# A change to a kernel

A Trainium2 kernel in raw Bass. Each change is traced through the code before it is run; then its result is given, and at the end why.

## The inputs

The reference program's inputs, by name, type and shape:

~~~text
L0_attn_a_X: float32 [4, 512, 128]
L0_attn_a_W_Q: float32 [128, 128]
L0_attn_a_W_K: float32 [128, 128]
L0_attn_a_W_V: float32 [128, 128]
L0_attn_b_time_maa_x: float32 [128]
L0_attn_b_time_maa: float32 [4, 1, 1, 128]
L0_attn_b_maa_w1: float32 [128, 128]
L0_attn_b_maa_w2: float32 [4, 32, 128]
L0_attn_b_decay_w1: float32 [64, 128]
L0_attn_b_decay_w2: float32 [64, 128]
L0_attn_b_aaa_w1: float32 [16, 128]
L0_attn_b_aaa_w2: float32 [16, 128]
L0_attn_b_kkk_w1: float32 [16, 128]
L0_attn_b_kkk_w2: float32 [16, 128]
L0_attn_b_gate_w1: float32 [128, 128]
L0_attn_b_gate_w2: float32 [128, 128]
L0_attn_b_ma_w1: float32 [16, 128]
L0_attn_b_ma_w2: float32 [16, 128]
L0_attn_b_mk_w1: float32 [16, 128]
L0_attn_b_mk_w2: float32 [16, 128]
L0_attn_b_time_decay: float32 [128]
L0_attn_b_time_faaaa: float32 [128]
L0_attn_b_time_aaaaa: float32 [128]
L0_attn_b_time_misc_a: float32 [128]
L0_attn_b_time_misc_k: float32 [128]
L0_attn_b_Wr: float32 [128, 128]
L0_attn_b_Wk: float32 [128, 128]
L0_attn_b_Wv: float32 [128, 128]
L0_attn_b_Wo: float32 [128, 128]
L0_attn_b_ln_w: float32 [128]
L0_attn_b_ln_b: float32 [128]
L0_ffn_Wqkv: float32 [6, 128, 3072]
L0_ffn_q_scale: float32 [6, 64]
L0_ffn_k_scale: float32 [6, 64]
L0_ffn_Wo: float32 [6, 1024, 128]
L0_ffn_ln_g: float32 [6, 128]
L0_ffn_ln_b: float32 [6, 128]
L0_ffn_W1: float32 [6, 128, 682]
L0_ffn_b1: float32 [6, 682]
L0_ffn_W2: float32 [6, 341, 128]
L0_ffn_b2: float32 [6, 128]
~~~

## The kernel

This version passes the check below. Parts that the changes do not touch are left out, as marked.

~~~python
from collections import namedtuple
from contextlib import ExitStack
import numpy as np
import concourse.bass as bass
from concourse import mybir
F32 = mybir.dt.float32
I32 = mybir.dt.int32
ALU = mybir.AluOpType
ACT = mybir.ActivationFunctionType
AX = mybir.AxisListType
P = 128
DIM = 128
BATCH, SEQ = 4, 512
EPS = 1e-5
LOWEST = -3.0e38
DEPTH, HEADS, HD, WINDOW = 6, 16, 64, 32
INNER = HEADS * HD
# ... lines 18 to 24 stand in the diff
def retention(nc, shared, ins, x_dram, tables, scales):
    x, ident = shared["x"], shared["ident"]
    with ExitStack() as ctx:
        def sb(name, shape):
            return ctx.enter_context(nc.sbuf_tensor("ret_" + name, shape, F32))
        def sem(name):
            return ctx.enter_context(nc.semaphore("ret_" + name))
# ... lines 32 to 36 left out
        mhalf = sb("mhalf", [P, 4])
        stats = sb("stats", [P, 16, 6])
        meanvar = sb("meanvar", [P, 16, 2])
        rstd = sb("rstd", [P, 16])
# ... lines 41 to 44 left out
        k_t = sb("k_t", [P, 2, SEQ])
# ... lines 46 to 55 left out
        consts_set, stats_set, var_set, rstd_set = sem("consts_set"), sem("stats_set"), sem("var_set"), sem("rstd_set")
# ... lines 57 to 61 left out
        pe_pt, pt_set, pe_o, x_set = sem("pe_pt"), sem("pt_set"), sem("pe_o"), sem("x_set")
        block = ctx.enter_context(nc.Block())
# ... lines 64 to 66 left out
        def _(sp):
            load_x(sp, 0)
            sp.dma_start(ident[:, :], tables["ident"]).then_inc(w_in, 16)
            sp.dma_start(w[:, :, :], ins["table_ret_w"]).then_inc(w_in, 16)
            sp.dma_start(xpos[:, :, :], ins["table_xpos"]).then_inc(xpos_in, 16)
            for b in range(1, BATCH):
                load_x(sp, b)
            sp.dma_start(decay[:, :], ins["table_decay"]).then_inc(decay_in, 16)
            sp.dma_start(base[:, :, :, :], tables["rot"]).then_inc(rest_in, 16)
            for n in range(2):
                sp.dma_start(qk_scale[:, n, :, :], scales[n].partition_broadcast(P)).then_inc(rest_in, 16)
            sp.dma_start(shared["mask"][:, :], tables["mask"]).then_inc(rest_in, 16)
            sp.wait_ge(rest_in, 64)
        @block.tensor
        def _(pe):
            def turn_in(b):
                pe.wait_ge(xn_set, b + 1)
                if b:
                    pe.wait_ge(rotated, 4 * b - 1)
                for T in range(4):
                    last = pe.transpose(banks[0][:, T * P:(T + 1) * P], x_n[:, b % 2, T, :], ident[:, :])
                last.then_inc(pe_x, 1)
# ... lines 89 to 121 left out
            def weigh(n):
                pe.wait_ge(pt_set, n + 1)
                pe.wait_ge(v_set, n // 4 + 1)
                if n:
                    pe.wait_ge(x_set, n)
# ... lines 127 to 155 left out
        def _(act):
            def keep_x(b):
                act.wait_ge(pe_x, b + 1)
                if b > 1:
                    act.wait_ge(pe_v, b - 1)
                act.copy(x_t[:, b % 2, :], banks[0][:, :]).then_inc(xt_set, 1)
            def keep_v(b):
                act.wait_ge(pe_v, b + 1)
                if b > 1:
                    act.wait_ge(pe_o, 4 * (b - 1))
                act.copy(v[:, b % 2, :, :], banks[2][:, :].rearrange("p (t d) -> p t d", t=4)).then_inc(v_set, 1)
            act.preload_act_table_set(TABLE)
            keep_x(0)
            keep_v(0)
            for n in range(RET_TILES + 1):
                b, i = n // 4 + 1, n % 4
                if n:
                    act.wait_ge(pe_pt, n)
                    if n > 2:
                        act.wait_ge(pe_o, n - 2)
                    act.copy(p_t[:, (n - 1) % 2, :], banks[5 + (n - 1) % 2][:, :]).then_inc(pt_set, 1)
                if n < RET_TILES:
                    act.wait_ge(max_set, n + 1)
                    if n >= 2:
                        act.wait_ge(prob_set, n - 1)
                    act.activation(e[:, n % 2, :], banks[3 + n % 2][:, :], ACT.Exp, bias=neg_max[:, n:n + 1],
                                   accum_out=row_sum[:, n:n + 1]).then_inc(e_set, 1)
                if b < BATCH and i == 0:
                    keep_x(b)
                if b < BATCH and i == 3:
                    keep_v(b)
        @block.vector
        def _(dve):
            def statistics(b):
                dve.wait_ge(x_in[b], 16)
                for T in range(4):
# ... lines 192 to 194 left out
                    dve.bn_aggr(meanvar[:, n, :], stats[:, n, :]).then_inc(stats_set, 1)
            def normed(b):
                dve.wait_ge(rstd_set, b + 1)
                if b > 1:
                    dve.wait_ge(pe_x, b - 1)
                for T in range(4):
                    n = 4 * b + T
                    last = dve.tensor_scalar(x_n[:, b % 2, T, :], x[:, n, :], meanvar[:, n, 0:1], rstd[:, n:n + 1],
                                             ALU.subtract, ALU.mult)
                last.then_inc(xn_set, 1)
# ... lines 205 to 220 left out
            def output(n):
                dve.wait_ge(pe_o, n + 1)
                dve.tensor_tensor(x[:, n, :], banks[7][:, 0:DIM], x[:, n, :], ALU.add).then_inc(x_set, 1)
            dve.memset(mhalf[:, :], -0.5).then_inc(consts_set, 1)
# ... lines 225 to 262 left out
        def _(pool):
            def inverse_std(b):
                rows = slice(4 * b, 4 * b + 4)
                pool.wait_ge(consts_set, 1)
                pool.wait_ge(stats_set, 8 * b + 8)
                pool.tensor_scalar(rstd[:, rows], meanvar[:, rows, 1], EPS, 1.0, ALU.add, ALU.mult).then_inc(var_set, 1)
                pool.wait_ge(var_set, b + 1)
                pool.tensor_tensor(rstd[:, rows], rstd[:, rows], mhalf[:, :], ALU.pow).then_inc(rstd_set, 1)
            def join(b, i, to):
                pool.wait_ge(rotated, 4 * b + i + 2)
                if b > 1:
                    pool.wait_ge(pe_s, 4 * (b - 1))
                pool.tensor_tensor(to[:, b % 2, :], turned[:, i, :], turned[:, i + 1, :], ALU.add).then_inc(joined, 1)
            inverse_std(0)
            join(0, 0, q_t)
            join(0, 2, k_t)
            for b in range(1, BATCH):
                inverse_std(b)
            for b in range(1, BATCH):
                join(b, 0, q_t)
                join(b, 2, k_t)
CHUNKS = ("k0", "q0", "k1", "q1")
PARTS = {"k0": 0, "q0": 1, "k1": 2, "q1": 3, "v0": 4, "v1": 5}
GROUPS = TILES // 4
NAMES = (
# ... lines 288 to 292 left out
    "hid0", "hid1", "hid2", "pe_down", "x_set",
) + tuple(f"{kind}_{c}" for kind in ("proj", "rotated", "squared", "summed", "roped", "united", "turned", "kept")
# ... lines 295 to 300 stand in the diff
    with ExitStack() as ctx:
        def sb(name, shape):
            return ctx.enter_context(nc.sbuf_tensor(shared["tag"] + name, shape, F32))
        def ps(name):
            return ctx.enter_context(nc.psum_tensor(shared["tag"] + name, [P, 512], F32))
# ... lines 306 to 309 left out
        vec = sb("vec", [P, 2, 9])
        center_m = sb("center_m", [P, P])
        mean_m = sb("mean_m", [P, P])
        eps = sb("eps", [P, 1])
        shift_back = sb("shift_back", [P, 1])
        mhalf = sb("mhalf", [P, 16])
        stats = sb("stats", [P, 16, 6])
        meanvar = sb("meanvar", [P, 16, 2])
        rstd = sb("rstd", [P, 16])
        xst = sb("xst", [P, BATCH, SEQ + 4])
# ... lines 320 to 329 left out
        k_t = sb("k_t", [P, PAIRS, WINDOW + SEQ])
        v_nat = sb("v_nat", [P, 2, 2, 8, HD])
        v_w = sb("v_w", [P, 2, 4, 8, HD])
        s_m = sb("s_m", [P, 2, 2, 8, 2 * WINDOW])
# ... lines 334 to 343 left out
        work = [ps(f"work{n}") for n in range(4)]
        bank_s = [ps("bank_s0"), ps("bank_s1")]
        bank_o = ctx.enter_context(nc.psum_tensor(shared["tag"] + "bank_o", [P, 2, 512], F32))
        done, passed = shared["done"], shared["passed"]
        loads = shared["loads"]
        qkv_in, wo_in, mlp_in = loads["qkv"], loads["wo"], loads["mlp"]
        v_in = [loads["v0"], loads["v1"]]
        run = shared["run"]
        tile0, group0, layer0 = run * TILES, run * GROUPS, run * DEPTH
# ... lines 353 to 359 stand in the diff
            "t_q0": (3, 3, 1, 1),
# ... lines 361 to 381 left out
        def wait(eng, name, tile):
            if isinstance(tile, int) and not 0 <= tile < TILES:
                return
            eng.wait_ge(done[name], tile + (tile0 + 1))
# ... lines 386 to 390 left out
        def wait_x(eng, group):
            if isinstance(group, int) and not -BATCH <= group < GROUPS:
                return
            eng.wait_ge(done["x_set"], group + (x0 + 1))
# ... lines 395 to 415 left out
        block = ctx.enter_context(nc.Block())
        @block.sync
        def _(sp):
# ... lines 419 to 422 left out
            def load_wo(layer):
                sp.dma_start(w_o[:, layer % 2, :, :], w["wo"][layer]).then_inc(wo_in, 16)
            def load_mlp(layer):
# ... lines 426 to 428 left out
                sp.dma_start(vec[:, half, :], w["vec"][layer]).then_inc(mlp_in, 16)
# ... lines 430 to 446 left out
            def layer_loads(layer, first, last):
                for n in range(16):
                    spread_values(layer, n)
                    if not last:
# ... lines 451 to 457 left out
                        if n == 11:
                            sp.wait_ge(mlp_in, 48 * layer + 48 * (layer0 + 1))
                            apart(sp, layer)
                            if not first:
                                sp.wait_ge(done["x_set"], 4 * layer + x0)
# ... lines 463 to 477 left out
            sp.wait_ge(consts_set, N_CONSTS * (run + 1))
# ... lines 479 to 482 left out
            sp.wait_ge(wo_in, 16 * (layer0 + DEPTH))
# ... lines 484 to 489 stand in the diff
                if not live(t):
# ... lines 491 to 506 left out
            def scores(t, T, g, part):
# ... lines 508 to 512 left out
                for hp in range(4 * part, 4 * part + 4):
                    for j in range(2):
                        rows = slice(64 * j, 64 * j + 64)
# ... lines 516 to 529 left out
            def weigh(t, T, g, j):
# ... lines 531 to 533 left out
                if j == FIRST_PV:
                    pe.wait_ge(v_in[T % 2], (2 * g.number + (tile0 // 2 + T // 2 + 1)) * 160)
# ... lines 536 to 556 left out
            def center(g, bank):
                if not live_group(g):
                    return
                wait(pe, "mid_set", 4 * g.number + 3)
                pe.matmul(bank[:, :], center_m[:, :], mshift[:, g.pair, 0:SEQ], start=True, stop=True
                          ).then_inc(done["pe_center"], 1)
            def variance(g, bank):
# ... lines 564 to 566 left out
                pe.matmul(bank[:, :], mean_m[:, :], c_sq[:, :], start=True, stop=True).then_inc(done["pe_var"], 1)
# ... lines 568 to 574 left out
            def down(g, bank):
                if not live_group(g):
                    return
                for k in range(3):
                    wait_group(pe, f"hid{k}", g)
# ... lines 580 to 585 stand in the diff
                    wait(pe, "kept_k1", N - 5)
                    project(*at(3), "q1", work[(0 + row) % 4])
                    wait(pe, "squared_k1", N - 3)
                    project(*at(5), "v1", work[(1 + row) % 4])
# ... lines 590 to 622 left out
                elif T == 1:
# ... lines 624 to 655 left out
                    wait(pe, "pt_set0", N - 6)
                    project(*at(4), "v0", work[(0 + row) % 4])
# ... lines 658 to 663 stand in the diff
                    wait(pe, "squared_k1", N - 3)
                    project(*at(5), "v1", work[(3 + row) % 4])
# ... lines 666 to 670 left out
                    turn(*at(4), "k0", work[(1 + row) % 4])
                    wait(pe, "squared_q1", N - 3)
# ... lines 673 to 678 stand in the diff
                    project(*at(2), "k0", work[(1 + row) % 4])
                    wait(pe, "pt_set1", N - 6)
# ... lines 681 to 698 left out
                elif T == 3:
# ... lines 700 to 735 left out
                    wait(pe, "mid_set", N - 7)
                    project(*at(4), "v0", work[(0 + row) % 4])
# ... lines 738 to 756 stand in the diff
                if not live(t):
                    return
# ... lines 759 to 764 left out
            def guess(t, T, g):
# ... lines 766 to 769 left out
                act.activation(y_n[:, :], ssq[:, T % 2, :, :].rearrange("p c h -> p (c h)"), ACT.Ln,
                               scale=float(2 ** RSQRT_SHIFT)).then_inc(done["log_set"], 1)
# ... lines 772 to 774 left out
            def keep(t, T, g, c):
# ... lines 776 to 786 left out
                act.copy(out, src).then_inc(done["kept_" + c], 1)
            def values_out(t, T, g, gp):
# ... lines 789 to 791 left out
                if live(t - 1):
                    act.wait_ge(v_in[(T - 1) % 2], (2 * g.number + (tile0 // 2 + (T - 1) // 2 + 1)) * 160)
# ... lines 794 to 822 left out
            def center_out(g):
# ... lines 824 to 826 left out
                for k in range(3):
                    wait_group(act, f"pe_gate{k}", g.number - 1)
                    wait_group(act, f"pe_lin{k}", g.number - 1)
                act.copy(x_c[:, :], work[(BANK["ct"] + g.row) % 4][:, :]).then_inc(done["center_set"], 1)
            def inv_std(g):
# ... lines 832 to 834 left out
                wait_group(act, "xn_set", g.number - 1)
                act.activation(std[:, :], work[(BANK["va"] + g.row) % 4][:, :], ACT.Ln, bias=eps[:, :]).then_inc(done["std_read"], 1)
# ... lines 837 to 845 left out
            def gelu(g, k):
                if not live_group(g):
                    return
                n = min(P, HID - P * k)
                wait_group(act, f"pe_gate{k}", g)
# ... lines 851 to 856 stand in the diff
                if T == 3:
# ... lines 858 to 863 left out
                keep(*at(4), "k0")
# ... lines 865 to 870 stand in the diff
                    act.preload_act_table_set(TABLE)
                if T == 1 and live_group(G - 3):
                    act.preload_act_table_set(TABLE)
# ... lines 874 to 888 left out
                    gelu(of(2), 0)
# ... lines 890 to 899 stand in the diff
            def rotate(t, T, g, c):
# ... lines 901 to 916 left out
            def sum_squares(t, T, g, c):
# ... lines 918 to 921 left out
                dve.tensor_reduce(ssq[:, T % 2, i, :], sq[:, i % 2, :].rearrange("p (h d) -> p h d", h=8),
                                  AX.X, ALU.add).then_inc(done["summed_" + c], 1)
            def norms(t, T, g, step):
# ... lines 925 to 940 left out
                else:
                    wait(dve, "norm2", t)
                    wait(dve, "united_" + LAST_UNIT, t - 2)
                    dve.scalar_tensor_tensor(rnorm[:, T % 2, :, :].rearrange("p c h -> p (c h)"), u, 1.5, y,
                                             ALU.add, ALU.mult).then_inc(done["unit_set"], 1)
# ... lines 946 to 970 left out
            def mid(t, T, g):
# ... lines 972 to 974 left out
                if T == 0:
                    wait_x(dve, g.number - 2)
                bank = work[(BANK["wo"][T] + g.row) % 4]
# ... lines 978 to 987 left out
            def hidden(g, k):
# ... lines 989 to 994 left out
                dve.scalar_tensor_tensor(h, work[(BANK[f"wa{k}"] + g.row) % 4][0:n, :], vec[0:n, g.half, 5 + k:6 + k], h, ALU.add, ALU.mult
                                         ).then_inc(done[f"hid{k}"], 1)
            def finish(g):
                if not live_group(g):
                    return
# ... lines 1000 to 1009 stand in the diff
                    finish(of(3))
# ... lines 1011 to 1030 left out
                    hidden(of(2), 0)
                rotate(*at(1), "q1")
# ... lines 1033 to 1043 stand in the diff
            for n in range(16):
# ... lines 1045 to 1068 stand in the diff
                if not live(t):
                    return
                wait_x(pool, g.number - BATCH)
                wait(pool, "proj_" + LAST_IN, t - 4)
                apart(pool, t)
                pool.tensor_copy(xs[:, T, :], xst[:, g.row, P * T:P * (T + 1)]).then_inc(done["staged"], 1)
# ... lines 1075 to 1098 left out
            def scale_probs(t, T, g, j):
                if not live(t):
                    return
                wait(pool, f"inv{j}", t)
# ... lines 1103 to 1108 stand in the diff
                rope(*at(1), "q0")
                unit(*at(2), "q0")
# ... lines 1111 to 1114 left out
                rope(*at(1), "k1")
                rope(*at(1), "q1")
# ... lines 1117 to 1127 stand in the diff
HS = 8
EPS_HEAD = 0.00064
PIECE = 64
PIECES = SEQ // PIECE
SCAN_COLS = BATCH * PIECES
ROOT_E = float(np.exp(-0.5))
def counted(ctx, nc, prefix, order):
    where = {}
    for engine, names in order.items():
        semaphore = ctx.enter_context(nc.semaphore(f"{prefix}_{engine}_steps"))
        for n, name in enumerate(names):
            assert name not in where
            where[name] = (semaphore, n + 1)
    def done(instruction, *name):
        instruction.then_inc(where[name][0], 1)
    def need(engine, *names):
        for name in names:
            semaphore, count = where[name]
            engine.wait_ge(semaphore, count)
    return done, need
def mixer(nc, shared, ins):
    with ExitStack() as ctx:
        def sb(name, shape):
            return ctx.enter_context(nc.sbuf_tensor("mix_" + name, shape, F32))
# ... lines 1152 to 1162 left out
        vec = {n: vecs[:, i:i + 1] for i, n in enumerate(VECS)}
# ... lines 1164 to 1166 left out
ALL_B = range(BATCH)
# ... lines 1168 to 1207 left out
def mixer_inputs(nc, shared, ins, mats, vecs, mat, vec, kept):
    x, ident = shared["x"], shared["ident"]
    with ExitStack() as ctx:
        def sb(name, shape):
            return ctx.enter_context(nc.sbuf_tensor("mixin_" + name, shape, F32))
        mhalf = sb("mhalf", [P, 4])
        stats = sb("stats", [P, 16, 6])
        meanvar = sb("meanvar", [P, 16, 2])
        rstd = sb("rstd", [P, 16])
# ... lines 1217 to 1223 left out
        half = sb("half", [P, 1])
# ... lines 1225 to 1244 left out
        loaded = ctx.enter_context(nc.semaphore("mixin_loaded"))
        spread_in = ctx.enter_context(nc.semaphore("mixin_spread_in"))
        done, need = counted(ctx, nc, "mixin", in_order())
        block = ctx.enter_context(nc.Block())
        @block.sync
        def _(sp):
            sp.dma_start(vecs[:, :], ins["table_vec"]).then_inc(loaded, 16)
            sp.dma_start(mats[:, :, :], ins["table_mix"]).then_inc(loaded, 16)
            sp.dma_start(kept["spread"][:, :, :], ins["table_spread"]).then_inc(spread_in, 16)
            sp.wait_ge(spread_in, 16)
# ... lines 1255 to 1267 left out
            def log(b, groups):
                need(pe, ("lo_t", b))
                for g in groups:
                    rows = slice(32 * g, 32 * g + 32)
                    if b == 0 and g < 2:
                        need(pe, ("xc", g))
                    else:
                        n = 4 * b + g - 2
                        need(pe, ("xm_part", n // 4, n % 4))
                    done(pe.matmul(banks[g % 2][:, :], mat["maa2"][rows, :], lo_t[rows, b, :], start=True, stop=True),
                         "pe_log", b, g)
# ... lines 1279 to 1435 left out
            def normed(b):
                need(dve, ("rstd", b))
                for T in range(4):
                    n = 4 * b + T
                    last = dve.tensor_scalar(x_n[:, b, T * P:(T + 1) * P], x[:, n, :], meanvar[:, n, 0:1],
                                             rstd[:, n:n + 1], ALU.subtract, ALU.mult)
                done(last, "x_n", b)
# ... lines 1443 to 1571 left out
        def _(pool):
            for b in ALL_B:
                rows = slice(4 * b, 4 * b + 4)
                need(pool, ("consts",), ("st", b, "whole", 3))
                done(pool.tensor_scalar(rstd[:, rows], meanvar[:, rows, 1], EPS, 1.0, ALU.add, ALU.mult), "var", b)
                need(pool, ("var", b))
                done(pool.tensor_tensor(rstd[:, rows], rstd[:, rows], mhalf[:, :], ALU.pow), "rstd", b)
            def whole_xm(b):
                for g in range(4):
                    need(pool, ("xm_part", b, g))
                    done(pool.tensor_tensor(xm_of(b, g), xm_of(b, g), xc[:, b, 1:SEQ + 1], ALU.add), "xm", b, g)
            def rates(b):
                need(pool, ("a", b), ("ma", b))
                done(pool.tensor_tensor(ma[:, b, :], a[:, b, :], ma[:, b, :], ALU.mult), "kept_share", b)
            whole_xm(0)
            whole_xm(1)
            rates(0)
            whole_xm(2)
            rates(1)
            whole_xm(3)
            rates(2)
            rates(3)
SCAN_STEPS = 8
SCAN_BLOCKS = PIECE // SCAN_STEPS
SCAN_FILLS = tuple(n + str(i) for n in ("k", "kk", "r", "b") for i in range(4))
SCAN_WIDE = SCAN_FILLS[4:]
FIRST_FEED = 1
READ_STEPS = SCAN_STEPS // 2
# ... lines 1600 to 1608 left out
def scan_order():
# ... lines 1610 to 1612 left out
    for p in range(SCAN_BLOCKS):
        wide = SCAN_WIDE if p + 1 < SCAN_BLOCKS else ("last",)
        pe += [("fill", p + 1, f) for f in wide] + [("read", p, 0)]
        act += [("wide", p + 1, f) for f in wide] + [("read_out", p, 0)]
        if p + 1 < SCAN_BLOCKS:
            pe += ([("fill", p + 2, f) for f in SCAN_FILLS[0:4]] if p + 2 < SCAN_BLOCKS else []) + [("read", p, 1)]
            act += [("read_out", p, 1)]
        for s in range(SCAN_STEPS):
# ... lines 1621 to 1627 stand in the diff
    pe += [(n, b) for n in ("pe_var", "pe_out") for b in ALL_B]
    act += [("entry", 1)] + END_ACT
    dve += [("last_seen",), ("last_state",), ("items",), ("y_tail",), ("y_last",), ("wide_m", 1), ("wide_m", 2)]
    for c in range(1, PIECES):
        dve += [("entry", c)] if c > 1 else []
        dve += [("sum", c), ("centered", c), ("wide_s", c)]
        dve += [("wide_m", c + 2)] if c + 2 < PIECES - 1 else []
    dve += [(n, b) for n in ("bonus", "gated_bonus", "gate_w") for b in ALL_B]
    for b in ALL_B:
# ... lines 1637 to 1643 stand in the diff
            return ctx.enter_context(nc.sbuf_tensor("scan_" + name, shape, F32))
        x, ident, spread = shared["x"], shared["ident"], kept["spread"]
        ring = 2 * SCAN_STEPS
        state = sb("state", [P, 2, SCAN_COLS, HS])
        u = sb("u", [P, 2, SCAN_COLS])
        seen = sb("seen", [P, 1 + ring, 2, SCAN_COLS, HS])
        kr_wide = sb("kr_wide", [P, ring, 2, SCAN_COLS, HS])
        b_wide = sb("b_wide", [P, ring, SCAN_COLS, HS])
        vk = sb("vk", [P, ring, SCAN_COLS, HS])
        update = seen[:, 0, :, :, :]
        wl_wide = sb("wl_wide", [P, SCAN_COLS, HS])
        local = sb("local", [P, BATCH, PIECES, HS])
        entry = sb("entry", [P, BATCH, PIECES, HS])
# ... lines 1657 to 1659 left out
        eps = sb("eps", [P, 1])
        banks = [ctx.enter_context(nc.psum_tensor(f"scan_bank{n}", [P, 512], F32)) for n in range(8)]
        done, need = counted(ctx, nc, "scan", scan_order())
# ... lines 1663 to 1699 left out
        gather_in = ctx.enter_context(nc.semaphore("scan_gather_in"))
        gather = spread
        block = ctx.enter_context(nc.Block())
        @block.sync
        def _(sp):
            need(sp, ("fill", SCAN_BLOCKS, "last"), ("pe_last_w",))
            sp.dma_start(gather[:, :, :], ins["table_gather"]).then_inc(gather_in, 16)
        @block.tensor
        def _(pe):
            def fill(p, f):
# ... lines 1710 to 1713 left out
                bank = fill_bank(p, f)
                if f == "last":
                    to = bank[:, 0:SCAN_COLS * HS].rearrange("p (c j) -> p c j", j=HS)
                    for j in range(HS):
                        last = pe.matmul(to[:, :, j], spread[:, j, :], r_last, start=True, stop=True)
                else:
                    source = by_time[f[:-1]][:, :, p * SCAN_STEPS:(p + 1) * SCAN_STEPS]
                    to = in_pairs(bank).rearrange("p s c j -> p c s j")
                    for n in range(2):
# ... lines 1723 to 1729 stand in the diff
                    need(pe, ("last_w_wide",))
                first = 1 + p % 2 * SCAN_STEPS + half * READ_STEPS
                for j in range(HS):
                    last = pe.matmul(banks[6 + half][:, 0:READ_STEPS * 2 * SCAN_COLS].rearrange(
# ... lines 1734 to 1867 left out
        def _(dve):
# ... lines 1869 to 1880 left out
            def flat(ap):
                return ap.rearrange("p n c j -> p n (c j)")
# ... lines 1883 to 1886 left out
            for i in range(4):
                f = "kk" + str(i)
                need(dve, ("fill", 0, f))
                done(dve.tensor_copy(kr_wide[:, slots_of(0), 0, :, 2 * i:2 * i + 2], in_pairs(fill_bank(0, f))),
                     "wide", 0, f)
            for p in range(SCAN_BLOCKS):
# ... lines 1893 to 1924 stand in the diff
                    [P, BATCH, P // HS, HS]), mat["ones"].rearrange("p (h j) -> p h j", j=HS).unsqueeze(1).broadcast_to(
                    [P, BATCH, P // HS, HS]), ALU.mult), *name)
            def item(half, c):
                return state[:, half, :, :].rearrange("p (b c) j -> p b c j", b=BATCH)[:, :, c, :]
            def widen_m(c):
                block_diagonal(wide_m(c), item(1, c), "wide_m", c)
            def enter(c):
                need(dve, ("carry", c - 1), ("entry", 1))
                done(dve.tensor_tensor(entry[:, :, c, :], carried(c - 1), local[:, :, c - 1, :], ALU.add), "entry", c)
# ... lines 1934 to 1964 left out
            def output(b):
                need(dve, ("pe_out", b))
                rows = x[:, 4 * b:4 * b + 4, :]
# ... lines 1968 to 1978 left out
            for b in ALL_B:
# ... lines 1980 to 1986 left out
                done(dve.tensor_tensor(gated[:, b, :], banks[b][:, :], guess[:, b, :], ALU.mult), "normed", b)
                need(dve, ("normed", b), ("gated_bonus", b))
                done(dve.tensor_tensor(gated[:, b, :], gated[:, b, :], bonus[:, b, :], ALU.add), "gated", b)
                if b:
                    output(b - 1)
# ... lines 1992 to 2010 stand in the diff
            return ctx.enter_context(nc.sbuf_tensor(name, shape, F32))
        shared = {
            "x": sb("x_outer", [P, 16, DIM]),
            "ident": sb("ident", [P, P]),
            "mask": sb("band", [P, 4 * WINDOW]),
# ... lines 2016 to 2024 stand in the diff
        for phase in phases:
            if phase == "retention":
                retention(nc, shared, ins, ins["L0_attn_a_X"], tables, (ins["L0_ffn_q_scale"], ins["L0_ffn_k_scale"]))
# ... lines 2028 to 2035 stand in the diff
    q = np.arange(P)[:, None] % WINDOW
    c = np.arange(2 * WINDOW)[None, :]
    seen = (c >= q) & (c <= q + WINDOW)
    seen = np.concatenate([seen, seen & ((np.arange(P)[:, None] >= WINDOW) | (c >= WINDOW))], 1)
    t["mask"] = np.where(seen, f(0), f(-1e30)).astype(f)
    pos = np.arange(SEQ, dtype=f)
    half = np.arange(0, HD, 2, dtype=f)
# ... lines 2043 to 2051 left out
    half = DIM // 2
# ... lines 2053 to 2073 left out
def stack_layout(ins):
    f = np.float32
    qkv = ins.pop("L0_ffn_Wqkv").reshape(DEPTH, DIM, 3, HEADS, HD)
# ... lines 2077 to 2079 left out
    wo = ins.pop("L0_ffn_Wo").reshape(DEPTH, 2, 2, 2, 2, HD, DIM)
# ... lines 2081 to 2084 left out
    vec = np.zeros((DEPTH, P, 9), f)
# ... lines 2086 to 2089 left out
        for kind, first in enumerate((HID, 0)):
# ... lines 2091 to 2135 left out
def kernel(**inputs):
# ... lines 2137 to 2140 left out
    ins = {k: nc.dram_tensor(k, v.shape, mybir.dt.from_np(v.dtype), kind="ExternalInput").ap()
# ... lines 2142 to 2145 left out
~~~

## The check

Each version is built for the chip and then run in the instruction-level simulator with its race detector on. The run must end, and the outputs must be finite and agree with the reference within bounds. A version can fail by a data race, a semaphore race, a deadlock, NaN or inf, wrong values, a read of memory that it has not written, or a refusal by the build. The simulator fills memory that was never written with NaN and refuses most reads of bytes that still belong to an earlier tile.

## Change 1, to the kernel above

~~~diff
--- before.py
+++ after.py
@@ -18,7 +18,7 @@
 PAIRS = HEADS // 2
 HID = DIM * 4 * 2 // 3
 TILES = DEPTH * BATCH * SEQ // P
-N_CONSTS = 9
+N_CONSTS = 8
 RET_PARTS = ("q", "q_swapped", "k", "k_swapped")
 RET_TILES = BATCH * SEQ // P
 ROT_EACH = 2
@@ -295,6 +295,7 @@
           for c in CHUNKS) + ("norm0", "norm1", "norm2", "log_set", "guessed")
 RSQRT_SHIFT = 16
 TABLE = "natural_log_exp_and_others"
+GELU_TABLE = "gelu_and_others"
 Group = namedtuple("Group", ("number", "layer", "row", "pair", "half"))
 def ffn_stack(nc, shared, w):
     xo, ident, rot, mask = shared["x"], shared["ident"], shared["rot"], shared["mask"]
@@ -353,7 +354,13 @@
         x0 = run * (GROUPS + BATCH) + BATCH
         entry = shared["entry"]
         consts_set, x_var, x_stats, x_rstd = (entry[n] for n in ("consts_set", "x_var", "x_stats", "x_rstd"))
-        xn_nat, x_turned, x_back, pe_back = (entry[n] for n in ("xn_nat", "x_turned", "x_back", "pe_back"))
+        xn_nat, x_turned, x_back, pe_back, x_added = (entry[n] for n in (
+            "xn_nat", "x_turned", "x_back", "pe_back", "x_added"))
+        early = [bank_s[0][:, :], bank_s[1][:, :], bank_o[:, 0, :], bank_o[:, 1, :]]
+        def natural(s):
+            return s_m[:, s // 2, s % 2, :, :].rearrange("p a b -> p (a b)")
+        def is_slot(n, which):
+            return isinstance(n, int) and n == which
         BANK = {
             "p_q1": (1, 1, 0, 3),
             "p_v1": (2, 0, 0, 3),
@@ -484,6 +491,12 @@
             sp.wait_ge(mlp_in, 48 * (layer0 + DEPTH))
             sp.wait_ge(v_in[0], 160 * (tile0 + TILES) // 2)
             sp.wait_ge(v_in[1], 160 * (tile0 + TILES) // 2)
+            for s in range(BATCH if shared["out"] is not None else 0):
+                sp.wait_ge(x_added, BATCH * run + s + 1)
+                sp.dma_start(shared["out"][s].rearrange("(t p) d -> p t d", p=P), xo[:, 4 * s:4 * s + 4, :]
+                             ).then_inc(loads["stored"], 16)
+            if shared["out"] is not None:
+                sp.wait_ge(loads["stored"], 16 * BATCH)
         @block.tensor
         def _(pe):
             def project(t, T, g, c, bank):
@@ -580,6 +593,21 @@
                     n = min(P, HID - P * k)
                     last = pe.matmul(bank[:, :], w_2[0:n, g.half, k, :], hid[0:n, k, :], start=k == 0, stop=k == 2)
                 last.then_inc(done["pe_down"], 1)
+            def turn_in(s):
+                pe.wait_ge(xn_nat, 16 * run + 4 * s + 4)
+                for n in range(4):
+                    last = pe.transpose(work[s][:, P * n:P * (n + 1)],
+                                        natural(s)[:, P * n:P * (n + 1)], ident[:, :])
+                last.then_inc(x_turned, 1)
+            def turn_back(s):
+                if s == BATCH - 1:
+                    wait_x(pe, GROUPS - 1)
+                else:
+                    pe.wait_ge(x_back, (BATCH - 1) * run + s + 1)
+                for n in range(4):
+                    last = pe.transpose(early[s][:, P * n:P * (n + 1)],
+                                        natural(s)[:, P * n:P * (n + 1)], ident[:, :])
+                last.then_inc(pe_back, 1)
             def slot(N, T, G, at, of):
                 row = of(0).row
                 if T == 0:
@@ -658,6 +686,8 @@
                     scores(*at(4), 1)
                     wait(pe, "mid_set", N - 7)
                     up(of(3), "lin", 2, work[(1 + row) % 4])
+                    if is_slot(N, TILES + 9):
+                        turn_back(0)
                 elif T == 2:
                     wait(pe, "kept_k1", N - 5)
                     project(*at(3), "q1", work[(2 + row) % 4])
@@ -673,6 +703,9 @@
                     turn_probs(*at(6), 1, work[(2 + row) % 4])
                     wait(pe, "v_out1", N - 5)
                     up(of(3), "lin", 1, work[(3 + row) % 4])
+                    if is_slot(N, TILES + 10):
+                        turn_back(1)
+                        turn_back(2)
                     wait(pe, "kept_q0", N - 4)
                     turn(*at(4), "q1", work[(0 + row) % 4])
                     wait(pe, "kept_k0", N - 4)
@@ -738,19 +771,10 @@
                     scores(*at(4), 1)
             pe.wait_ge(consts_set, N_CONSTS * (run + 1))
             for s in range(BATCH):
-                pe.wait_ge(xn_nat, 16 * run + 4 * s + 4)
-                for n in range(4):
-                    last = pe.transpose(work[s][:, P * n:P * (n + 1)],
-                                        s_m[:, s // 2, s % 2, 2 * n:2 * n + 2, :], ident[:, :])
-                last.then_inc(x_turned, 1)
+                turn_in(s)
             wait_x(pe, -1)
             slots(pe, slot)
-            for s in range(BATCH):
-                pe.wait_ge(x_back, BATCH * run + s + 1)
-                for n in range(4):
-                    last = pe.transpose(work[s][:, P * n:P * (n + 1)],
-                                        s_m[:, s // 2, s % 2, 2 * n:2 * n + 2, :], ident[:, :])
-                last.then_inc(pe_back, 1)
+            turn_back(BATCH - 1)
         @block.scalar
         def _(act):
             def square(t, T, g, c):
@@ -851,6 +875,10 @@
                 wait_group(act, "pe_down", g.number - 1)
                 act.activation(hid[0:n, k, :], work[(BANK[f"wg{k}"] + g.row) % 4][0:n, :], ACT.Gelu, bias=vec[0:n, g.half, 2 + k:3 + k]
                                ).then_inc(done[f"gelu{k}"], 1)
+            def enter(s):
+                act.wait_ge(x_turned, BATCH * run + s + 1)
+                act.copy(xst[0:64, s, 0:SEQ], work[s][0:64, :])
+                act.copy(xst[64:P, s, 1:SEQ + 1], work[s][64:P, :]).then_inc(done["x_set"], 1)
             def slot(N, T, G, at, of):
                 if T == 3:
                     center_out(of(2))
@@ -865,6 +893,8 @@
                 heads_out(*at(7), 1)
                 if T == 3:
                     gain_bias(of(2))
+                if is_slot(N, TILES + 7):
+                    act.preload_act_table_set(GELU_TABLE)
                 probs_out(*at(6), 1)
                 keep(*at(4), "q1")
                 if T == 0 and live_group(G - 2):
@@ -890,10 +920,7 @@
             act.wait_ge(consts_set, N_CONSTS * (run + 1))
             act.preload_act_table_set(TABLE)
             for s in range(BATCH):
-                act.wait_ge(x_turned, BATCH * run + s + 1)
-                bank = work[s]
-                act.copy(xst[0:64, s, 0:SEQ], bank[0:64, :])
-                act.copy(xst[64:P, s, 1:SEQ + 1], bank[64:P, :]).then_inc(done["x_set"], 1)
+                enter(s)
             slots(act, slot)
         @block.vector
         def _(dve):
@@ -1000,10 +1027,36 @@
                 wait_group(dve, "pe_down", g)
                 bank = work[(BANK["w2"] + g.row) % 4]
                 for rows, first in ((slice(0, 64), 0), (slice(64, P), 1)):
-                    last = dve.scalar_tensor_tensor(xst[rows, g.row, first:first + SEQ], bank[rows, :], vec[rows, g.half, 8:9],
+                    to = xst[rows, g.row, first:first + SEQ]
+                    if isinstance(g.number, int) and g.number == GROUPS - 1:
+                        to = natural(BATCH - 1)[rows, :]
+                    last = dve.scalar_tensor_tensor(to, bank[rows, :], vec[rows, g.half, 8:9],
                                                     mshift[rows, g.pair, first:first + SEQ], ALU.add, ALU.add)
                 last.then_inc(done["x_set"], 1)
+            def normed(first, last):
+                dve.wait_ge(x_rstd, 2 * run + (1 if first == 0 else 2))
+                for n in range(first, last):
+                    dve.tensor_scalar(natural(n // 4)[:, P * (n % 4):P * (n % 4 + 1)], xo[:, n, :], meanvar[:, n, 0:1],
+                                      rstd[:, n:n + 1], ALU.subtract, ALU.mult).then_inc(xn_nat, 1)
+            def turn_round(s):
+                back = natural(s)
+                dve.tensor_copy(back[0:64], xst[0:64, s, 0:SEQ])
+                dve.tensor_copy(back[64:P], xst[64:P, s, 1:SEQ + 1]).then_inc(x_back, 1)
+            def add_to_outer(s):
+                dve.wait_ge(pe_back, BATCH * run + s + 1)
+                rows = xo[:, 4 * s:4 * s + 4, :]
+                dve.tensor_tensor(rows, early[s][:, :].rearrange("p (t d) -> p t d", t=4), rows, ALU.add
+                                  ).then_inc(x_added, 1)
             def slot(N, T, G, at, of):
+                if is_slot(N, TILES + 7):
+                    wait_x(dve, GROUPS - 2)
+                    wait(dve, "pe_pt0", TILES - 1)
+                    wait(dve, "pe_pt1", TILES - 1)
+                    for s in range(BATCH - 1):
+                        turn_round(s)
+                if is_slot(N, TILES + 10):
+                    for s in range(BATCH - 1):
+                        add_to_outer(s)
                 if T == 2:
                     mid_norm(of(2))
                 if T == 2:
@@ -1033,11 +1086,6 @@
                 invert(*at(4), 0)
                 mask_max(*at(3), 0)
                 mask_max(*at(3), 1)
-            dve.memset(mhalf[:, :], -0.5).then_inc(consts_set, 1)
-            dve.memset(eps[:, :], EPS).then_inc(consts_set, 1)
-            dve.memset(shift_back[:, :], float(0.5 * np.log(2.0 ** RSQRT_SHIFT))).then_inc(consts_set, 1)
-            dve.memset(mean_m[:, :], 1.0 / P).then_inc(consts_set, 1)
-            dve.tensor_scalar(center_m[:, :], ident[:, :], 1.0 / P, None, ALU.subtract).then_inc(consts_set, 1)
             for n in range(16):
                 dve.bn_stats(stats[:, n, :], xo[:, n, :]).then_inc(x_stats, 1)
             dve.wait_ge(x_stats, 32 * run + 16)
@@ -1045,24 +1093,12 @@
                 dve.bn_aggr(meanvar[:, n, :], stats[:, n, :]).then_inc(x_stats, 1)
             dve.memset(xst[64:P, :, 0:1], 0.0).then_inc(consts_set, 1)
             dve.memset(mshift[64:P, :, 0:1], 0.0).then_inc(consts_set, 1)
-            dve.memset(k_t[:, :, 0:WINDOW], 0.0).then_inc(consts_set, 1)
             dve.memset(v_nat[96:P, 1, :, :, :], 0.0).then_inc(consts_set, 1)
-            dve.wait_ge(x_rstd, run + 1)
-            for n in range(16):
-                dve.tensor_scalar(s_m[:, n // 8, n // 4 % 2, 2 * (n % 4):2 * (n % 4) + 2, :].rearrange("p a b -> p (a b)"),
-                                  xo[:, n, :], meanvar[:, n, 0:1], rstd[:, n:n + 1], ALU.subtract, ALU.mult
-                                  ).then_inc(xn_nat, 1)
+            normed(0, 4)
+            normed(4, 16)
             wait_x(dve, -1)
             slots(dve, slot)
-            wait_x(dve, GROUPS - 1)
-            for s in range(BATCH):
-                back = s_m[:, s // 2, s % 2, :, :].rearrange("p a b -> p (a b)")
-                dve.tensor_copy(back[0:64], xst[0:64, s, 0:SEQ])
-                dve.tensor_copy(back[64:P], xst[64:P, s, 1:SEQ + 1]).then_inc(x_back, 1)
-            for s in range(BATCH):
-                dve.wait_ge(pe_back, BATCH * run + s + 1)
-                rows = xo[:, 4 * s:4 * s + 4, :]
-                dve.tensor_tensor(rows, work[s][:, :].rearrange("p (t d) -> p t d", t=4), rows, ALU.add)
+            add_to_outer(BATCH - 1)
         @block.gpsimd
         def _(pool):
             def stage(t, T, g):
@@ -1103,6 +1139,12 @@
                 s = s_m[:, T % 2, j, :, :]
                 pool.tensor_tensor(s, s, inv[:, j, :].unsqueeze(2).broadcast_to([P, 8, 2 * WINDOW]), ALU.mult
                                    ).then_inc(done[f"prob{j}"], 1)
+            def inverse_std(n, first, last):
+                pool.wait_ge(x_stats, 32 * run + 16 + last)
+                cols = slice(first, last)
+                pool.tensor_scalar(rstd[:, cols], meanvar[:, cols, 1], EPS, 1.0, ALU.add, ALU.mult).then_inc(x_var, 1)
+                pool.wait_ge(x_var, 3 * run + 1 + n)
+                pool.tensor_tensor(rstd[:, cols], rstd[:, cols], mhalf[:, cols], ALU.pow).then_inc(x_rstd, 1)
             def slot(N, T, G, at, of):
                 stage(*at(0))
                 rope(*at(1), "k0")
@@ -1117,11 +1159,14 @@
                 off_max(*at(3), 0)
                 unit(*at(2), "k1")
                 off_max(*at(3), 1)
-            pool.wait_ge(consts_set, N_CONSTS * run + 1)
-            pool.wait_ge(x_stats, 32 * run + 32)
-            pool.tensor_scalar(rstd[:, :], meanvar[:, :, 1], EPS, 1.0, ALU.add, ALU.mult).then_inc(x_var, 1)
-            pool.wait_ge(x_var, run + 1)
-            pool.tensor_tensor(rstd[:, :], rstd[:, :], mhalf[:, :], ALU.pow).then_inc(x_rstd, 1)
+            pool.memset(mhalf[:, :], -0.5).then_inc(x_var, 1)
+            pool.memset(eps[:, :], EPS).then_inc(consts_set, 1)
+            pool.memset(shift_back[:, :], float(0.5 * np.log(2.0 ** RSQRT_SHIFT))).then_inc(consts_set, 1)
+            pool.memset(mean_m[:, :], 1.0 / P).then_inc(consts_set, 1)
+            pool.tensor_scalar(center_m[:, :], ident[:, :], 1.0 / P, None, ALU.subtract).then_inc(consts_set, 1)
+            pool.memset(k_t[:, :, 0:WINDOW], 0.0).then_inc(consts_set, 1)
+            inverse_std(1, 0, 4)
+            inverse_std(2, 4, 16)
             slots(pool, slot)
 MATS = ("maa1", "maa2", "r", "k", "v", "o", "gate1", "gate2", "wa1", "wa2", "k1", "k2", "ones", "mean")
 VECS = ("maa_x", "maa0", "maa1", "maa2", "maa3", "decay", "faaaa", "aaaaa", "misc_a", "misc_k", "ln_w", "ln_b")
@@ -1621,7 +1666,7 @@
             dve += [("seen", p, s)]
             if 0 <= s - FIRST_FEED < 4 and p + 1 < SCAN_BLOCKS:
                 dve += [("fed", p + 1, s - FIRST_FEED)]
-            dve += [("u", p, s), ("v_added", p, s), ("rank_one", p, s), ("state", p, s)]
+            dve += [("u", p, s), ("rank_one", p, s), ("v_added", p, s), ("state", p, s)]
     pe += [("locals",), ("carry", 1), ("own", 0), ("carry", 2), ("own", 1), ("own", 2), ("carry", 3), ("own", 3),
            ("cross", 1), ("carry", 4), ("cross", 2), ("carry", 5), ("cross", 3), ("carry", 6), ("cross", 4),
            ("cross", 5), ("cross", 6), ("cross", 7)]
@@ -1637,7 +1682,8 @@
         dve += [(n, b) for n in ("half_step", "scale", "normed", "gated")]
         dve += [("out", b - 1)] if b else []
     dve += [("out", BATCH - 1)]
-    return {"pe": pe, "act": act, "dve": dve, "pool": [("guess_w", b) for b in ALL_B]}
+    return {"pe": pe, "act": act, "dve": dve, "pool": [("r_seen", p, s) for p in range(SCAN_BLOCKS) for s in range(SCAN_STEPS)]
+            + [("guess_w", b) for b in ALL_B]}
 def mixer_scan(nc, shared, ins, mat, vec, kept):
     with ExitStack() as ctx:
         def sb(name, shape):
@@ -1723,7 +1769,7 @@
                         last = pe.matmul(to[:, :, :, n], spread[:, 2 * int(f[-1]) + n, :], source, start=True, stop=True)
                 done(last, "fill", p, f)
             def read(p, half):
-                need(pe, ("seen", p, half * READ_STEPS + READ_STEPS - 1))
+                need(pe, ("r_seen", p, half * READ_STEPS + READ_STEPS - 1))
                 if p:
                     need(pe, ("read_out", p - 1, half))
                 elif half:
@@ -1893,32 +1939,28 @@
                 for s in range(SCAN_STEPS):
                     slot = p % 2 * SCAN_STEPS + s
                     if s == 0:
-                        need(dve, ("wide", p, "kk3"), ("wide", p, "r3"))
-                        if p > 1:
-                            need(dve, ("read", p - 2, 1))
+                        need(dve, ("wide", p, "kk3"))
                         if p:
                             need(dve, ("state", p - 1, SCAN_STEPS - 1))
                     else:
                         need(dve, ("state", p, s - 1))
-                    done(dve.tensor_tensor(
-                        seen[:, 0:slot + 2:slot + 1, :, :, :].rearrange("p k f c j -> p k f (c j)"),
-                        flat(state[:, :, :, :]).unsqueeze(1).broadcast_to([P, 2, 2, SCAN_COLS * HS]),
-                        flat(kr_wide[:, slot, :, :, :]).unsqueeze(2).broadcast_to([P, 2, 2, SCAN_COLS * HS]), ALU.mult),
-                        "seen", p, s)
+                    done(dve.tensor_tensor(flat(seen[:, 0, :, :, :]), flat(state[:, :, :, :]), kr_wide[:, slot, 0, :, :].rearrange(
+                        "p c j -> p (c j)").unsqueeze(1).broadcast_to([P, 2, SCAN_COLS * HS]), ALU.mult), "seen", p, s)
                     if 0 <= s - FIRST_FEED < 4 and p + 1 < SCAN_BLOCKS:
                         feed(p + 1, s - FIRST_FEED)
                     need(dve, ("seen", p, s))
                     done(dve.tensor_reduce(u[:, :, :], seen[:, 0, :, :, :], AX.X, ALU.add), "u", p, s)
                     if s == 0:
-                        need(dve, ("fed", p, 3))
-                    done(dve.tensor_tensor(state[:, 0, :, :], state[:, 0, :, :], vk[:, slot, :, :], ALU.add),
-                         "v_added", p, s)
-                    if s == 0:
                         need(dve, ("wide", p, "b3"))
                     need(dve, ("u", p, s))
                     done(dve.tensor_tensor(update, u[:, :, :].unsqueeze(3).broadcast_to([P, 2, SCAN_COLS, HS]),
                                            both_halves(b_wide[:, slot, :, :]), ALU.mult), "rank_one", p, s)
-                    need(dve, ("rank_one", p, s))
+                    if s == 0:
+                        need(dve, ("fed", p, 3))
+                    need(dve, ("r_seen", p, s))
+                    done(dve.tensor_tensor(state[:, 0, :, :], state[:, 0, :, :], vk[:, slot, :, :], ALU.add),
+                         "v_added", p, s)
+                    need(dve, ("rank_one", p, s), ("v_added", p, s))
                     done(dve.tensor_tensor(state[:, :, :, :], state[:, :, :, :], update, ALU.add), "state", p, s)
             def block_diagonal(to, part, *name):
                 done(dve.tensor_tensor(to.rearrange("p b (h j) -> p b h j", j=HS), part.unsqueeze(2).broadcast_to(
@@ -1992,19 +2034,24 @@
             output(BATCH - 1)
         @block.gpsimd
         def _(pool):
+            for p in range(SCAN_BLOCKS):
+                for s in range(SCAN_STEPS):
+                    slot = p % 2 * SCAN_STEPS + s
+                    if s == 0:
+                        need(pool, ("wide", p, "r3"))
+                        if p > 1:
+                            need(pool, ("read", p - 2, 1))
+                        need(pool, ("state", p - 1, SCAN_STEPS - 1) if p else ("start",))
+                    else:
+                        need(pool, ("state", p, s - 1))
+                    done(pool.tensor_tensor(
+                        seen[:, 1 + slot, :, :, :].rearrange("p f c j -> p f (c j)"),
+                        state[:, :, :, :].rearrange("p f c j -> p f (c j)"),
+                        kr_wide[:, slot, 1, :, :].rearrange("p c j -> p (c j)").unsqueeze(1).broadcast_to(
+                            [P, 2, SCAN_COLS * HS]), ALU.mult), "r_seen", p, s)
             for b in ALL_B:
                 need(pool, ("gate_w", b), ("guess_sq", b))
                 done(pool.tensor_tensor(guess[:, b, :], guess[:, b, :], kept["g"][:, b, :], ALU.mult), "guess_w", b)
-def store(nc, shared, out):
-    with ExitStack() as ctx:
-        stored = ctx.enter_context(nc.semaphore("stored"))
-        block = ctx.enter_context(nc.Block())
-        @block.sync
-        def _(sp):
-            for b in range(BATCH):
-                sp.dma_start(out[b].rearrange("(t p) d -> p t d", p=P), shared["x"][:, 4 * b:4 * b + 4, :]
-                             ).then_inc(stored, 16)
-            sp.wait_ge(stored, 16 * BATCH)
 def program(nc, ins, out, phases=("retention", "stack0", "mixer", "stack1")):
     with ExitStack() as ctx:
         def sb(name, shape):
@@ -2016,9 +2063,9 @@
             "rot": sb("rot_tables", [P, DEPTH, 4, 4, HD]),
         }
         shared["done"] = {n: ctx.enter_context(nc.semaphore("ffn_" + n)) for n in NAMES}
-        shared["loads"] = {n: ctx.enter_context(nc.semaphore("ffn_in_" + n)) for n in ("qkv", "wo", "mlp", "v0", "v1")}
+        shared["loads"] = {n: ctx.enter_context(nc.semaphore("ffn_in_" + n)) for n in ("qkv", "wo", "mlp", "v0", "v1", "stored")}
         shared["entry"] = {n: ctx.enter_context(nc.semaphore("ffn_" + n)) for n in (
-            "consts_set", "x_var", "x_stats", "x_rstd", "xn_nat", "x_turned", "x_back", "pe_back")}
+            "consts_set", "x_var", "x_stats", "x_rstd", "xn_nat", "x_turned", "x_back", "pe_back", "x_added")}
         shared["passed"] = ctx.enter_context(nc.semaphore("ffn_passed"))
         tables = {k: ins["table_" + k] for k in ("ident", "mask", "rot")}
         stack_weights = {k: ins["table_ffn_" + k] for k in ("qkv", "wo", "w1", "w2", "vec")}
@@ -2028,8 +2075,8 @@
             elif phase == "mixer":
                 mixer(nc, shared, ins)
             else:
-                ffn_stack(nc, {**shared, "tag": phase + "_", "run": int(phase == "stack1")}, stack_weights)
-        store(nc, shared, out)
+                run = int(phase == "stack1")
+                ffn_stack(nc, {**shared, "tag": phase + "_", "run": run, "out": out if run else None}, stack_weights)
 def shape_tables():
     f = np.float32
     t = {"ident": np.eye(P, dtype=f)}
~~~

### Trace

1. The hunks in diff order.
 - `N_CONSTS` goes 9 → 8; `GELU_TABLE` and the semaphore `x_added` are new.
 - `early` = two `bank_s` banks plus the two halves of `bank_o`; `natural(s)` = a [P, 512] view of `s_m`; `is_slot` is new.
 - SP now stores `out` itself with `x_added` and `stored`; `store` is gone.
 - PE: `turn_in`; `turn_back(0)` at slot TILES+9, 1 and 2 at TILES+10, 3 after the slots, all into `early`.
 - ACT: `enter`, and a GELU preload at TILES+7.
 - DVE: the last `finish` writes `natural(3)`; `normed`, `turn_round` at TILES+7, `add_to_outer` at TILES+10 and at the end.
 - Five constants move to Pool; the inverse deviation is split into columns 0:4 and 4:16.
 - Scan: `r_seen` on Pool, `seen` halved on DVE, `rank_one` before `v_added`; PE `read` waits on `r_seen`.

2. Count of `consts_set`. Pool increments for eps, shift_back, mean_m, center_m and k_t: 5. DVE increments for xst, mshift and v_nat: 3. The total is 8 = `N_CONSTS`, so the waits at 8 and 16 each need every increment of their run. Pool issues its five before `inverse_std`, so no wait loops back. PE and ACT wait on the full total; DVE passes `wait_x(dve, -1)`, which follows ACT's `enter`. `center_m` on Pool reads only `ident`, an SBUF operand, filled in retention. Closed.

3. `x_var`, `x_rstd`, `x_stats`. Run 0: memset → 1, first tensor_scalar → 2, wait `3*0+1+1` = 2; second → 3, wait 3. Run 1 waits are 5 and 6 after starting at 3. So `mhalf` and `rstd` are finished before the pow. `x_stats` has 16 + 16 increments; Pool waits 20, meaning four bn_aggr, then 32. `x_rstd` has two per run, and DVE waits `2*run+1` and `2*run+2`. `xn_nat` still gets 16. All agree.

4. Is `natural` the old view? `s_m` is [P, 2, 2, 8, 64]; `s//2, s%2` selects 8*64 = 512 columns, and columns 128n to 128n+128 are the old `2*n:2*n+2`. For n = 13: s = 3, indices (1, 1), the same as `n // 8, n // 4 % 2`. Same bytes.

5. Where do the special slots fall? TILES = 96, GROUPS = 24. Slot 103 has T=3, 105 has T=1, 106 has T=2, matching PE's branches. DVE line 1009 `if T == 2:` is followed by `finish(of(3))`, so group 22 finishes at slot 102 and group 23 at slot 106. Does `wait_x(dve, GROUPS - 2)` at the head of slot 103 wait for a later instruction of DVE itself? No: group 22's finish was issued in slot 102. The slot driver is left out, so whether N is a Python int in the drain is not visible; the printed `isinstance(tile, int) and not 0 <= tile < TILES` shows that out-of-range tiles are treated as ints.

6. `turn_round` overwrites `s_m`. The last readers are PE's probability transposes, `turn_probs(*at(6), ...)`, tile 95 at slot 101. DVE waits `pe_pt0` and `pe_pt1` for TILES-1, covering all four quarters, natural(3) included, before the copies and before the later redirected `finish`. `xst` rows 0 to 2 hold groups 20 to 22, final by step 5. `x_back` gets 3 per run, and PE waits `3*run + s + 1`. Closed.

7. Are the `early` banks free? The last `scores(*at(4), ...)` is at PE slot 99. DVE's `mask_max(*at(3), ...)` for tile 95 is issued at slot 98, ahead of `x_back` on the same engine; the Trainium skill's VectorE page has the engine's queue strict FIFO, and the wait is on completed instructions. For `bank_o`, `heads_out(*at(7), 1)` for tile 95 is ACT slot 102. PE's `center` for group 23 waits `mid_set` of tile 95, which needs the output projection and so the heads; group 23's `up` in slots 105 and 106 depends on that. The banks are drained. `add_to_outer(s)` reads one bank while PE writes another, so no PSUM collision arises.

8. Correction to step 7's attribution: the strict FIFO statement stands on the PSUM and TensorE pages, not the VectorE page. The order argued is unchanged.

9. Deadlock at slot 106? DVE starts with `add_to_outer(0..2)`, waiting `pe_back` 3. PE gives that right after `up(of(3), "lin", 1, ...)`. Can that `up` need DVE work issued after these adds? DVE's `finish` for the group needs `down`, which needs `hid0` to `hid2`; `finish` stands at the head of slot 106, so `hidden(g, 1)` is issued before it, in an earlier slot, and itself waits for lin1. So lin1 cannot depend on slot 106. The printed waits just before it, `v_out1` at N-5 = 101, return as out of range. `turn_back(3)` comes after the slots and waits group 23's `x_set`. No cycle in the printed lines.

10. The last `finish`: `to` is [64, 512], as are bank and mshift; rows start at 0 or 64 in both. No later `stage` reads `xst` for group 24. PE waits `wait_x(pe, GROUPS - 1)` before reading natural(3). `pe_back` and `x_added` get 4 per run; SP in run 1 waits 5 to 8, so every store follows its add. `stored` reaches 64, waited in full.

11. The GELU preload at slot 103 follows `gain_bias(of(2))`; printed next is `gelu(of(2), 0)`. It touches no data, and `gelu_and_others` is a shipped set.

12. Scan step order. `counted` numbers names by list; the list is seen, fed, u, rank_one, v_added, state, and the code issues exactly that. Pool issues r_seen in p, s order and then guess_w. First trip, p=0, s=0: Pool waits r3 and `("start",)`. That name is not printed; its definition must lie in left-out lines, and no verdict rests on it. Shapes: all three operands are [P, 2, 256].

13. State hazards, p=3, s=2. Pool reads `state` after state(3,1). DVE's `v_added` writes half 0 only after `need(dve, ("r_seen", p, s))`; `state` then waits rank_one and v_added, so both halves are safe. `update` is read by `u`, waited before `rank_one` overwrites it; `seen` of the next step waits `state`. Pool never touches `update`.

14. `kr_wide` and `seen` rings. Does ACT refill r slots while Pool still reads them? Filling block p+1 overwrites p-1. ACT's list puts read_out(p-1, 1) before wide(p+1, ·); that read_out needs PE read(p-1, 1), which needs `("r_seen", p-1, 7)`. So the refill is ordered even if ACT's own unseen wait names only `seen`. Pool's write to a `seen` slot waits `("read", p - 2, 1)`. At p=7 the last v_added waits r_seen(7,7), so the tail is ordered too.

15. Weighing. No failing place was found. The riskiest new access is the redirected write of the last group into `s_m` together with the added DVE waits; `wait(dve, "pe_pt1", TILES - 1)` and the position of `finish` close it. Residual doubt sits in the unseen slot driver, `start` and ACT's waits. A pass is forecast.

Verdict before the run: it passes the check (chance of passing: 82 in 100).

### Result

The version passed the check. It also gave the right result on a Trainium2 chip.

## Why change 1 passed

A near version failed with a semaphore race:

~~~text
SemaphoreRace: DVE (I-19473) increments semaphore 194:ffn_consts_set from 6 to 7 and is not ordered after Pool (I-24769)'s wait for it >= 6, which can be met by Pool (I-24762) (incremented it to 1), Pool (I-24763) (incremented it to 2), Pool (I-24764) (incremented it to 3), Pool (I-24765) (incremented it to 4), Pool (I-24766) (incremented it to 5), Pool (I-24767) (incremented it to 6) and also by Pool (I-24762) (incremented it to 1), Pool (I-24763) (incremented it to 2), Pool (I-24764) (incremented it to 3), Pool (I-24765) (incremented it to 4), Pool (I-24766) (incremented it to 5) and this update: on hardware the wait may pass after either.
~~~

From that version to this one:

~~~diff
--- before.py
+++ after.py
@@ -19,5 +19,5 @@
 HID = DIM * 4 * 2 // 3
 TILES = DEPTH * BATCH * SEQ // P
-N_CONSTS = 9
+N_CONSTS = 8
 RET_PARTS = ("q", "q_swapped", "k", "k_swapped")
 RET_TILES = BATCH * SEQ // P
@@ -1144,5 +1144,5 @@
                 cols = slice(first, last)
                 pool.tensor_scalar(rstd[:, cols], meanvar[:, cols, 1], EPS, 1.0, ALU.add, ALU.mult).then_inc(x_var, 1)
-                pool.wait_ge(x_var, 2 * run + n)
+                pool.wait_ge(x_var, 3 * run + 1 + n)
                 pool.tensor_tensor(rstd[:, cols], rstd[:, cols], mhalf[:, cols], ALU.pow).then_inc(x_rstd, 1)
             def slot(N, T, G, at, of):
@@ -1160,5 +1160,5 @@
                 unit(*at(2), "k1")
                 off_max(*at(3), 1)
-            pool.memset(mhalf[:, :], -0.5).then_inc(consts_set, 1)
+            pool.memset(mhalf[:, :], -0.5).then_inc(x_var, 1)
             pool.memset(eps[:, :], EPS).then_inc(consts_set, 1)
             pool.memset(shift_back[:, :], float(0.5 * np.log(2.0 ** RSQRT_SHIFT))).then_inc(consts_set, 1)
@@ -1166,5 +1166,4 @@
             pool.tensor_scalar(center_m[:, :], ident[:, :], 1.0 / P, None, ALU.subtract).then_inc(consts_set, 1)
             pool.memset(k_t[:, :, 0:WINDOW], 0.0).then_inc(consts_set, 1)
-            pool.wait_ge(consts_set, N_CONSTS * run + 6)
             inverse_std(1, 0, 4)
             inverse_std(2, 4, 16)
~~~

The easiest place to break is the Pool wait that makes `mhalf` final before `ALU.pow` reads it.

The near version counted that memset on `consts_set`, and Pool waited `N_CONSTS * run + 6`, which is 6 in run 0. Six Pool increments were meant to meet it, but DVE's memsets of `xst`, `mshift` and `v_nat` increment the same semaphore. The message names this: DVE I-19473 takes it from 6 to 7, ordered neither after Pool I-24769's wait nor after the six Pool increments it counted, so five Pool increments plus that DVE one could meet the wait too. The rule comes from the message: a partial count that different increments can meet is a semaphore race.

Here `pool.memset(mhalf[:, :], -0.5).then_inc(x_var, 1)` moves the count to a semaphore which every printed increment raises from Pool. Each run adds three: memset, then two `tensor_scalar`. `pool.wait_ge(x_var, 3 * run + 1 + n)` gives 2 and 3 in run 0, 5 and 6 in run 1. Each wait needs every increment issued before it, and the next one stands behind it on the same queue.

`consts_set` keeps five Pool and three DVE increments. Its printed waits ask for `N_CONSTS * (run + 1)`, 8 or 16, so no subset can meet them.

The trace in hindsight. Steps 2 and 3 decided it: the full total of 8 on `consts_set`, and the `x_var` waits 2, 3, 5 and 6, recount correctly. Step 3 did not say that Pool alone raises `x_var`, which is what removes the race.

Step 1 miscounts in "Five constants move to Pool": the diff moves six initial writes, the zeros of `k_t` included, and step 2's five are those that still count on `consts_set`. For step 7's "the Trainium skill's VectorE page has the engine's queue strict FIFO", the statement is on the PSUM and TensorE pages, as step 8 says. Step 11 is false in "printed next is `gelu(of(2), 0)`": `probs_out`, `keep` and the `TABLE` preloads are printed between.

Steps 5, 9 and 12 rested on left-out lines: the slot driver, `of`, the order of `up` and `hidden`, and `("start",)`. The simulator run settles those for the check; the chip run separately gave the right result.

To carry over. When constants move to another engine, check each wait below the full total of a semaphore that two engines increment; where the other engine's increments are ordered neither with the wait nor with the increments it counts, a count of one engine's share is a semaphore race, and a semaphore only that engine raises, with the waits renumbered per run, removes it.
